# A change to a kernel

A Trainium2 kernel in raw Bass. Each change is traced through the code before it is run; then its result is given, and at the end why.

## The reference

~~~python
import numpy as np
import jax
import jax.numpy as jnp
def _softmax(x, axis=-1):
    return jax.nn.softmax(x, axis=axis)
def _gelu(x):
    return jax.nn.gelu(x, approximate=True)
def _silu(x):
    return jax.nn.silu(x)
def _sigmoid(x):
    return jax.nn.sigmoid(x)
def _layernorm(x, axis=-1, eps=1e-05):
    m = jnp.mean(x, axis=axis, keepdims=True)
    v = jnp.var(x, axis=axis, keepdims=True)
    return (x - m) / jnp.sqrt(v + eps)
def _scatter_add(tgt, idx, src, axis=0):
    return tgt.at[idx].add(src)
def _segment_sum(src, seg, n):
    return jax.ops.segment_sum(src, seg, n)
kernel_name = 'mk_adj_preln_d1_adj_r2_1bcdfb'
def setup_inputs(seed: int=0):
    np.random.seed(seed)
    _w = jnp.asarray
    def _rec_inputs():
        import jax
        import jax.numpy as jnp
        _gk = jax.random.key(seed)
        x = 7.22e-05 + 1 * jax.random.normal(jax.random.fold_in(_gk, 1), (64, 128, 1024), jnp.float32)
        _a = jax.random.bernoulli(jax.random.fold_in(_gk, 2), 0.015625, (128, 128))
        _a = jnp.logical_or(_a, jnp.swapaxes(_a, -1, -2))
        _a = jnp.logical_or(_a, jnp.eye(128, dtype=bool))
        _af = _a.astype(jnp.float32)
        _af = _af * jax.random.uniform(jax.random.fold_in(_gk, 3), (128, 128), jnp.float32, 0.05, 0.27663)
        adj = _af
        return (x, adj)
    x, adj = _rec_inputs()
    def _L0_gnn_setup():
        import jax, jax.numpy as jnp
        import numpy as np
        N, B, T = (1024, 16, 128)
        key = jax.random.key(seed)
        k1, k2, k3, k4 = jax.random.split(key, 4)
        x = jax.random.normal(k1, (B, T, N), dtype=jnp.float32)
        weight = jax.random.normal(k2, (T, T), dtype=jnp.float32) * (1.0 / np.sqrt(T))
        bias = jax.random.normal(k3, (T,), dtype=jnp.float32) * 0.01
        u = jax.random.uniform(k4, (N * N, 2), dtype=jnp.float32, minval=1e-06, maxval=1.0 - 1e-06)
        gumbel = -jnp.log(-jnp.log(u))
        return {'x': x, 'weight': weight, 'bias': bias, 'gumbel': gumbel}
    _L0_gnn_all = _L0_gnn_setup()
    _L0_gnn_in = {k: v for k, v in _L0_gnn_all.items() if k in ('bias', 'gumbel')}
    del _L0_gnn_all
    return {'x': x, 'adj': adj, 'L0_gnn_bias': _L0_gnn_in['bias'], 'L0_gnn_gumbel': _L0_gnn_in['gumbel']}
def reference(x, adj, L0_gnn_bias, L0_gnn_gumbel):
    import jax
    import jax.numpy as jnp
    def _L0_gnn_ref(x, weight, bias, gumbel):
        import jax, jax.numpy as jnp
        import numpy as np
        N, B, T = (1024, 16, 128)
        xp = jnp.transpose(x, (2, 0, 1))
        n = xp.shape[0]
        xs = jax.lax.stop_gradient(xp)
        x_avg = xs.mean(axis=1)
        x_norm = x_avg / jnp.maximum(jnp.linalg.norm(x_avg, axis=-1, keepdims=True), 1e-12)
        sim = (x_norm @ x_norm.T + 1.0) * 0.5
        sim_flat = sim.reshape(-1)
        score0 = sim_flat + gumbel[:, 0]
        score1 = 1.0 - sim_flat + gumbel[:, 1]
        adj = (score0 > score1).astype(xp.dtype).reshape(n, n)
        adj_sym = jnp.clip(adj + adj.T, 0.0, 1.0)
        nmask = jnp.clip(adj_sym + jnp.eye(n, dtype=xp.dtype), 0.0, 1.0)
        common = nmask @ nmask.T
        max_common = common.max()
        valid = adj_sym * (common > 1.0).astype(xp.dtype) > 0
        struct = jnp.where(valid, common / max_common * common, 0.0)
        W = adj * struct
        deg = W.sum(axis=0)
        dinv = jnp.where(deg > 0, deg ** (-0.5), 0.0)
        Wn = dinv[:, None] * W * dinv[None, :]
        xw = jnp.einsum('nbt,to->nbo', xp, weight)
        out = jnp.einsum('sd,sbt->dbt', Wn, xw) + bias
        return jnp.transpose(out, (1, 2, 0))
    h = jnp.maximum(_layernorm(x, axis=-1), 0.0)
    x = x + _L0_gnn_ref(h, adj, L0_gnn_bias, L0_gnn_gumbel)
    return x
_drawn_inputs = setup_inputs
def setup_inputs(seed=0):
    import zlib
    import numpy as np
    out = dict(_drawn_inputs(seed))
    spreads = {}
    factors = {'L0_gnn_bias': 6.086, 'L0_gnn_gumbel': 8.0}
    for name, (base, spread) in spreads.items():
        noise = np.random.default_rng([zlib.crc32(name.encode()), seed]).standard_normal(out[name].shape)
        drawn = base * np.exp(spread * noise) if base else spread * noise
        out[name] = jnp.asarray(drawn.astype(out[name].dtype))
    for name, factor in factors.items():
        out[name] = (out[name] * factor).astype(out[name].dtype)
    return out
~~~

## The kernel

This version passes the check below. Parts that the changes do not touch are left out, as marked.

~~~python
from contextlib import ExitStack
import concourse.bass as bass
from concourse import mybir
def bass_preln_graph_layer(
    nc: bass.Bass,
    x: bass.AP,
    adj: bass.AP,
    bias: bass.AP,
    gumbel: bass.AP,
    out: bass.AP,
):
    fp32 = mybir.dt.float32
    fp16 = mybir.dt.float16
    bf16 = mybir.dt.bfloat16
    int32 = mybir.dt.int32
    ALU = mybir.AluOpType
    ACT = mybir.ActivationFunctionType
    AX = mybir.AxisListType
    B, T, N = x.shape
    P = 128
    NB = N // P
    HALF = 512
    GROUPS = B // 4
    STREAMED = 3
    G_RING = 6
    LN_EPS = 1e-5
    NORM_EPS = 1e-12
    W_TOP = 2.0 ** 9
    H_UP = 2.0 ** 10
    B_UP = 2.0 ** 12
    C_DOWN = 1.0 / 8
    A_ONE = C_DOWN ** 2
    TINY = 1e-18
    EXPONENT = 0x7F800000
    def entry(g, k):
        return g if k == STREAMED else GROUPS + STREAMED * g + k
    PIECES = [(i, 0, N) for i in range(NB - 1)] + [(NB - 1, 0, HALF), (NB - 1, HALF, N)]
    gumbel_block = gumbel.rearrange("(i p j) c -> i p (j c)", p=P, j=N)
    ctx = ExitStack()
    with ctx:
        def sb(name, shape, dt=fp32):
            return ctx.enter_context(nc.sbuf_tensor(name, shape, dt))
        def sem(name):
            return ctx.enter_context(nc.semaphore(name))
# ... lines 45 to 48 left out
        hring = sb("hring", [P, STREAMED, N])
        adj_m = sb("adj_m", [P, NB, N], fp16)
        nm_m = sb("nm_m", [P, NB, N], fp16)
        gout = sb("gout", [P, 4, N])
        rs_row = sb("rs_row", [P, N])
# ... lines 54 to 70 left out
        x_sq = xring[:, 6, :]
        diag_n = xring[:, 7, :]
        xw_uf = xw_u[:, :, :, :].rearrange("p k a n -> p (k a n)").bitcast(fp32)
        a_hi = adj_m
        a_lo = goutf.bitcast(fp16).rearrange("p (a n) -> p a n", n=N)
        h32_first = [xw_uf[:, N:2 * N], xw_uf[:, 2 * N:3 * N], rs_row[:, :]]
        h32_later = [region_a[:, k, :] for k in range(STREAMED)]
        h16 = [hring[:, k, :].bitcast(fp16).rearrange("p (a n) -> p a n", n=N) for k in range(STREAMED)]
        diag_c = gout[:, 1, 0:HALF].bitcast(bf16)
        diag_r = gout[:, 2, :]
        ones_b = gout[:, 3, 0:P // 2].bitcast(bf16)
        w_in = gout[:, 3, 0:P]
        w_t = gout[:, 3, P:2 * P]
        w_s = sb("w_s", [P, P])
        w16 = sb("w16", [P, 2, P], fp16)
        ones16 = sb("ones16", [P, 2], fp16)
        ident = sb("ident", [P, P])
        ident16 = sb("ident16", [P, P], fp16)
        ones = sb("ones", [P, P])
        bias_c = sb("bias_c", [P, 1])
        l1 = sb("l1", [P, 1])
        w_pow = sb("w_pow", [P, 1])
        w_up = sb("w_up", [P, 1])
        w_back = sb("w_back", [P, 1])
        stats = sb("stats", [P, 2, 4, 2, 6])
        mv = sb("mv", [P, 2, 4, 2])
        ve4 = sb("ve4", [P, 2, 4])
        sd = sb("sd", [P, 2, 4])
        y0 = sb("y0", [P, 2, 4])
        nt = sb("nt", [P, 2, 4])
        rstd = sb("rstd", [P, 2, 4])
        nmr = sb("nmr", [P, 2, 4])
        threes = sb("threes", [P, 4])
        zeros = sb("zeros", [P, 4])
        wait_pad = sb("wait_pad", [P, 1])
        col_v = sb("col_v", [P, NB])
        col_s = sb("col_s", [P, NB])
# ... lines 108 to 111 left out
        dinv_up = sb("dinv_up", [P, NB])
        dinv16 = sb("dinv16", [P, NB], fp16)
        s_col = sb("s_col", [P, NB])
        c_col = sb("c_col", [P, NB])
        r_col = sb("r_col", [P, NB])
        psum = ctx.enter_context(nc.psum_tensor("psum", [P, 8 * HALF], fp32))
        big = [psum[:, 0:N], psum[:, N:2 * N]]
        xwp = [psum[:, 2 * N:3 * N], psum[:, 3 * N:4 * N]]
        sum_ps = big[0]
        wt_ps = big[1][:, 0:P]
        ws_ps = big[1][:, HALF:HALF + P]
        norm_ps = big[1][:, 0:NB]
        deg_ps = xwp[0][:, 0:NB]
        s_ps = xwp[0][:, HALF:HALF + NB]
        c_ps = xwp[0]
        r_ps = xwp[0]
        sym_ps = big + xwp
        consts = sem("consts")
        w_loaded = sem("w_loaded")
        bias_loaded = sem("bias_loaded")
        w_turned = sem("w_turned")
        w_scaled = sem("w_scaled")
        w_back_turned = sem("w_back_turned")
        w_ready = sem("w_ready")
        x_loaded = [sem(f"x_loaded{s}") for s in range(16)]
        g_loaded = [sem(f"g_loaded{s}") for s in range(G_RING)]
        dve_step = sem("dve_step")
        pool_step = sem("pool_step")
        stats_made = sem("stats_made")
        mv_made = sem("mv_made")
        ve_made = sem("ve_made")
        sd_made = sem("sd_made")
        y0_made = sem("y0_made")
        rstd_made = sem("rstd_made")
        h_made = sem("h_made")
        h_used = sem("h_used")
        pool_added = sem("pool_added")
        xw_done = sem("xw_done")
        hi_made = sem("hi_made")
        lo_made = sem("lo_made")
        xsum_made = sem("xsum_made")
        sq_made = sem("sq_made")
        norm_done = sem("norm_done")
        normv_made = sem("normv_made")
        norms_made = sem("norms_made")
        diagn_made = sem("diagn_made")
        rnrow_done = sem("rnrow_done")
        xnrm_made = sem("xnrm_made")
        sim_done = sem("sim_done")
        simh_made = sem("simh_made")
        onem_made = sem("onem_made")
        score0_made = sem("score0_made")
        score1_made = sem("score1_made")
        adj_made = sem("adj_made")
        sym_done = sem("sym_done")
        nm_even = sem("nm_even")
        nm_odd = sem("nm_odd")
        common_done = sem("common_done")
# ... lines 170 to 207 left out
        block = ctx.enter_context(nc.Block())
        def cached_xw(g, part):
            at = (g * 2 + part) * N
            return cache[:, bass.ds(at, N)]
        @block.sync
        def _(sp):
            def load_x(slot, g, k):
                sp.dma_start(x1[slot], x[entry(g, k), :, :]).then_inc(x_loaded[slot], 16)
            def load_gumbel(i):
                sp.dma_start(gum[i % G_RING], gumbel_block[i, :, :]).then_inc(g_loaded[i % G_RING], 16)
# ... lines 218 to 246 left out
            def store(g, k):
                sp.wait_ge(out_made, 4 * g + (k + 1))
                sp.dma_start(out[entry(g, k), :, :], gout[:, k, :]).then_inc(out_stored[k], 16)
            with sp.Fori(0, GROUPS // 2 - 1) as it:
                for s in range(8):
                    store(it * 2 + s // 4, s % 4)
                    load_x(s, it * 2 + (s // 4 + 2), s % 4)
            for s in range(8):
                store(GROUPS - 2 + s // 4, s % 4)
            for k in range(4):
                sp.wait_ge(out_stored[k], 16 * GROUPS)
        @block.gpsimd
        def _(pool):
            step = [0]
            def link(ins):
                step[0] += 1
                ins.then_inc(pool_step, 1)
                pool.wait_ge(pool_step, step[0])
            link(nc.gpsimd.memset(ident[:, :], 0.0))
            link(nc.gpsimd.affine_select(out=ident[:, :], in_=ident[:, :], compare_op=ALU.not_equal, fill=1.0,
                                         base=0, pattern=[[-1, P]], channel_multiplier=1))
            nc.gpsimd.tensor_copy(ident16[:, :], ident[:, :]).then_inc(consts, 1)
            link(nc.gpsimd.memset(ones16[:, :], 1.0))
            nc.gpsimd.memset(ones[:, :], 1.0).then_inc(consts, 1)
            link(nc.gpsimd.memset(threes[:, :], 3.0))
            link(nc.gpsimd.memset(zeros[:, :], 0.0))
            nc.gpsimd.memset(pool_sum, 0.0).then_inc(pool_added, 1)
            def newton(q, kk, y_ready, count, signal, base):
                pool.wait_ge(y_ready, count)
                y, v, t, r, m = y0[:, q, 0:kk], ve4[:, q, 0:kk], nt[:, q, 0:kk], rstd[:, q, 0:kk], nmr[:, q, 0:kk]
                nc.gpsimd.tensor_tensor(t, y, y, ALU.mult).then_inc(pool_step, 1)
                pool.wait_ge(pool_step, base + 1)
                nc.gpsimd.tensor_tensor(t, t, v, ALU.mult).then_inc(pool_step, 1)
                pool.wait_ge(pool_step, base + 2)
                nc.gpsimd.tensor_tensor(t, threes[:, 0:kk], t, ALU.subtract).then_inc(pool_step, 1)
                pool.wait_ge(pool_step, base + 3)
                nc.gpsimd.tensor_tensor(r, y, t, ALU.mult).then_inc(pool_step, 1)
                pool.wait_ge(pool_step, base + 4)
                nc.gpsimd.tensor_tensor(m, mv[:, q, 0:kk, 0], r, ALU.mult).then_inc(pool_step, 1)
                pool.wait_ge(pool_step, base + 5)
                nc.gpsimd.tensor_tensor(m, zeros[:, 0:kk], m, ALU.subtract).then_inc(signal, 1)
            base1 = step[0]
            def add(it, u, k):
                pool.wait_ge(h_made, it * 16 + (4 * u + k + 1))
                pool.wait_ge(pool_added, it * 8 + (2 * u + k + 1))
                nc.gpsimd.tensor_tensor(pool_sum, pool_sum, h1[(4 * u + k) % 8], ALU.add).then_inc(pool_added, 1)
            def pass1(it, first):
                for u in range(4):
                    newton(u % 2, 4, y0_made, it * 4 + (u + 1), rstd_made, it * 20 + (base1 + 5 * u))
                    if not (first and u == 0):
                        add(*((it, u - 1) if u else (it - 1, 3)), 1)
                    add(it, u, 0)
            pass1(0, True)
            with pool.Fori(1, GROUPS // 4) as it:
                pass1(it, False)
            add(GROUPS // 4 - 1, 3, 1)
            for i in range(NB):
                pool.wait_ge(onem_made, i + 1)
                pool.wait_ge(g_loaded[i % G_RING], 16 * (i // G_RING + 1))
                if i >= 2:
                    pool.wait_ge(adj_made, i - 1)
                nc.gpsimd.tensor_tensor(score1[i % 2], one_m[i % 2], gum[i % G_RING][:, 1:2 * N:2],
                                        ALU.add).then_inc(score1_made, 1)
            base2 = base1 + 5 * GROUPS
            newton(0, STREAMED, p_y0, 1, p_rstd, base2)
            for i in range(NB - 1):
                pool.wait_ge(ahi_made, i + 1)
                nc.gpsimd.tensor_tensor(a_lo[:, i, :], a_m[:, i, :], a_hi[:, i, :],
                                        ALU.subtract).then_inc(alo_pool, 1)
            pool.wait_ge(deg_done, 1)
            nc.gpsimd.memset(ones_b, 1.0).then_inc(onesb_made, 1)
            pool.wait_ge(rcol_made, 1)
            for j in range(NB):
                last = nc.gpsimd.tensor_tensor(diag_r[:, j * P:(j + 1) * P], ident[:, :],
                                               r_col[:, j:j + 1].to_broadcast([P, P]), ALU.mult)
            last.then_inc(diagr_made, 1)
            for i in range(0, NB, 2):
                pool.wait_ge(bhi_made, i + 1)
                nc.gpsimd.tensor_tensor(b_lo[:, i, :], a_m[:, i, :], b_hi[:, i, :],
                                        ALU.subtract).then_inc(blo_pool, 1)
            with pool.Fori(1, GROUPS) as g:
                newton(0, STREAMED, p_y0, g + 1, p_rstd, g * 5 + base2)
        @block.scalar
        def _(act):
            def normalise(x_tile, h_tile, q, k, signal):
                ins = nc.scalar.activation(h_tile, x_tile, ACT.Relu, bias=nmr[:, q, k:k + 1],
                                           scale=rstd[:, q, k:k + 1])
                if signal is not None:
                    ins.then_inc(signal, 1)
            def root(q, kk, signal):
                nc.scalar.activation(sd[:, q, 0:kk], ve4[:, q, 0:kk], ACT.Sqrt).then_inc(signal, 1)
            def hi_cached(g, u):
                act.wait_ge(xw_done, g + 1)
                nc.scalar.activation(cached_xw(g, 0), xwp[u], ACT.Copy).then_inc(hi_made, 1)
            act.wait_ge(ve_made, 1)
            root(0, 4, sd_made)
            def pass1(it, first, last):
                for u in range(4):
                    g = it * 4 + u
                    act.wait_ge(rstd_made, g + 1)
                    for k in range(4):
                        if not (first and u < 2):
                            if k < 2:
                                act.wait_ge(pool_added, g * 2 + (k - 2))
                            else:
                                act.wait_ge(h_used if k == 2 else xw_done, g * 2 - 3 if k == 2 else g - 1)
                        normalise(x1[4 * u + k], h1[(4 * u + k) % 8], u % 2, k, h_made)
                    if not (last and u == 3):
                        act.wait_ge(ve_made, g + 2)
                        root((u + 1) % 2, 4, sd_made)
                    if not (first and u == 0):
                        hi_cached(g - 1, (u + 1) % 2)
            pass1(0, True, False)
            with act.Fori(1, GROUPS // 4 - 1) as it:
                pass1(it, False, False)
            pass1(GROUPS // 4 - 1, False, True)
            act.wait_ge(xsum_made, 1)
            nc.scalar.activation(x_sq, x_sum, ACT.Square).then_inc(sq_made, 1)
            hi_cached(GROUPS - 1, 1)
            act.wait_ge(normv_made, 1)
            nc.scalar.activation(col_s[:, :], col_v[:, :], ACT.Sqrt).then_inc(norms_made, 1)
            for i in range(NB):
                act.wait_ge(sim_done, i + 1)
                if i >= 2:
                    act.wait_ge(score0_made, i - 1)
                nc.scalar.activation(sim_h[i % 2], big[i % 2], ACT.Copy, scale=0.5, bias=0.5).then_inc(simh_made, 1)
                act.wait_ge(simh_made, i + 1)
                if i >= 2:
                    act.wait_ge(score1_made, i - 1)
                nc.scalar.activation(one_m[i % 2], sim_h[i % 2], ACT.Copy, scale=-1.0, bias=1.0).then_inc(onem_made, 1)
            for i in range(0, NB, 2):
                act.wait_ge(sym_done, i + 1)
                nc.scalar.activation(nm_m[:, i, :], sym_ps[i % 4], ACT.Sign).then_inc(nm_even, 1)
            def normalise_streamed(x_tile, h32, k):
                normalise(x_tile, h32, 0, k, None)
                normalise(x_tile, h16[k][:, 0, :], 0, k, p_h)
            def high_a(p):
                i, c0, c1 = PIECES[p]
                act.wait_ge(a_made, p + 1)
                nc.scalar.activation(a_hi[:, i, c0:c1], a_m[:, i, c0:c1], ACT.Copy).then_inc(ahi_made, 1)
            for p, (i, c0, c1) in enumerate(PIECES):
                act.wait_ge(common_done, p + 1)
                nc.scalar.activation(a_m[:, i, c0:c1], big[i % 2][:, c0:c1], ACT.Square,
                                     scale=C_DOWN).then_inc(sq_common, 1)
# ... lines 391 to 393 left out
                if i == 0:
                    act.wait_ge(p_ve, 1)
                    root(0, STREAMED, p_sd)
                if i >= 1:
                    high_a(i - 1)
                    k = (i - 1) // 2
                    if i == 1:
                        act.wait_ge(p_rstd, 1)
                    if i % 2 == 1 and k < STREAMED:
                        normalise(x1[k], h32_first[k], 0, k, None)
                    elif k < STREAMED:
                        normalise(x1[k], h16[k][:, 0, :], 0, k, p_h)
            high_a(len(PIECES) - 1)
            def hi_streamed(n, k, src=xwp[1]):
                act.wait_ge(p_xw, n + 1)
                nc.scalar.activation(xw_u[:, k, 0, :], src, ACT.Copy, scale=1.0 / H_UP).then_inc(p_hi, 1)
            hi_streamed(0, 0)
            act.wait_ge(degv_made, 1)
            nc.scalar.activation(col_s[:, :], col_v[:, :], ACT.Sqrt).then_inc(degs_made, 1)
            hi_streamed(1, 1, big[0])
            for i in range(NB):
                act.wait_ge(b_made, i + 1)
                nc.scalar.activation(b_hi[:, i, :], a_m[:, i, :], ACT.Copy).then_inc(bhi_made, 1)
            hi_streamed(2, 2)
            act.wait_ge(rrow_done, 1)
            nc.scalar.activation(rs_row[:, :], r_ps, ACT.Copy).then_inc(rrow_made, 1)
            def pass2(it, us):
                for u in us:
                    g = it * 2 + u
                    act.wait_ge(p_ve, g + 2)
                    root(0, STREAMED, p_sd)
                    act.wait_ge(p_rstd, g + 2)
                    for k in range(STREAMED):
                        act.wait_ge(p_xw, g * 3 + (k + 1))
                        normalise_streamed(x1[4 * ((u + 1) % 2) + k], h32_later[k], k)
                    for k in range(STREAMED):
                        act.wait_ge(main_done, g * 4 + (k + 1))
                        hi_streamed(g * 3 + (k + 3), k)
            with act.Fori(0, GROUPS // 2 - 1) as it:
                pass2(it, (0, 1))
            pass2(GROUPS // 2 - 1, (0,))
        @block.vector
        def _(dve):
            step = [0]
            def link(ins):
                step[0] += 1
                ins.then_inc(dve_step, 1)
                dve.wait_ge(dve_step, step[0])
            def moments(x_tile, q, k, signal):
                nc.vector.bn_stats(stats[:, q, k, 0, :], x_tile[:, 0:HALF])
                nc.vector.bn_stats(stats[:, q, k, 1, :], x_tile[:, HALF:N]).then_inc(signal, 1)
            def variance(q, kk, up, stats_sem, n_stats, mv_sem, n_mv, ve_sem):
                dve.wait_ge(stats_sem, n_stats)
                nc.vector.memset(wait_pad[:, :], 0.0)
                for k in range(kk):
                    last = nc.vector.bn_aggr(mv[:, q, k, :], stats[:, q, k, :, :])
                last.then_inc(mv_sem, 1)
                dve.wait_ge(mv_sem, n_mv)
                nc.vector.tensor_scalar(ve4[:, q, 0:kk], mv[:, q, 0:kk, 1], LN_EPS, 4.0 / up ** 2, ALU.add,
                                        ALU.mult).then_inc(ve_sem, 1)
            def lo_cached(g, u):
                dve.wait_ge(hi_made, g + 1)
                nc.vector.tensor_tensor(cached_xw(g, 1), xwp[u], cached_xw(g, 0), ALU.subtract).then_inc(lo_made, 1)
            def tile_moments(it, u, k):
                dve.wait_ge(x_loaded[4 * u + k], it * 16 + 16)
                moments(x1[4 * u + k], u % 2, k, stats_made)
            for k in range(4):
                tile_moments(0, 0, k)
            variance(0, 4, 1.0, stats_made, 4, mv_made, 1, ve_made)
            dve.wait_ge(w_turned, 1)
            link(nc.vector.tensor_reduce(l1[:, :], wt_ps, AX.X, ALU.add, apply_absolute_value=True))
            link(nc.vector.tensor_scalar(l1[:, :], l1[:, :], 1e-30, None, ALU.max))
            link(nc.vector.tensor_scalar(w_pow[:, :].bitcast(int32), l1[:, :].bitcast(int32), EXPONENT, None,
                                         ALU.bitwise_and))
            link(nc.vector.reciprocal(w_up[:, :], w_pow[:, :]))
            link(nc.vector.tensor_scalar(w_up[:, :], w_up[:, :], W_TOP, None, ALU.mult))
            link(nc.vector.tensor_scalar(w_back[:, :], w_pow[:, :], 1.0 / W_TOP, None, ALU.mult))
            nc.vector.tensor_scalar(w_t, wt_ps, w_up[:, 0:1], None, ALU.mult).then_inc(w_scaled, 1)
            dve.wait_ge(w_back_turned, 1)
            link(nc.vector.tensor_copy(w_s[:, :], ws_ps))
            link(nc.vector.tensor_copy(w16[:, 0, :], w_s[:, :]))
            nc.vector.tensor_tensor(w16[:, 1, :], w_s[:, :], w16[:, 0, :], ALU.subtract).then_inc(w_ready, 1)
            def pass1(it, first, last):
                for u in range(4):
                    g = it * 4 + u
                    more = not (last and u == 3)
                    nxt = (it, u + 1) if u < 3 else (it + 1, 0)
                    if more:
                        tile_moments(*nxt, 0)
                    dve.wait_ge(sd_made, g + 1)
                    nc.vector.reciprocal(y0[:, u % 2, :], sd[:, u % 2, :]).then_inc(y0_made, 1)
                    if more:
                        for k in range(1, 4):
                            tile_moments(*nxt, k)
                    if not (first and u < 2):
                        lo_cached(g - 2, u % 2)
                    if more:
                        variance((u + 1) % 2, 4, 1.0, stats_made, g * 4 + 8, mv_made, g + 2, ve_made)
            pass1(0, True, False)
            with dve.Fori(1, GROUPS // 4 - 1) as it:
                pass1(it, False, False)
            pass1(GROUPS // 4 - 1, False, True)
            dve.wait_ge(h_used, 2 * GROUPS)
            dve.wait_ge(pool_added, 2 * GROUPS + 1)
            nc.vector.tensor_tensor(x_sum, sum_ps, pool_sum, ALU.add).then_inc(xsum_made, 1)
            def refine(v, y):
                link(nc.vector.tensor_tensor(col_t[:, :], y, y, ALU.mult))
                link(nc.vector.tensor_tensor(col_t[:, :], col_t[:, :], v, ALU.mult))
                link(nc.vector.tensor_scalar(col_t[:, :], col_t[:, :], -0.5, 1.5, ALU.mult, ALU.add))
                link(nc.vector.tensor_tensor(y, y, col_t[:, :], ALU.mult))
            dve.wait_ge(norm_done, 1)
            nc.vector.tensor_copy(col_v[:, :], norm_ps).then_inc(normv_made, 1)
            dve.wait_ge(norms_made, 1)
            link(nc.vector.tensor_scalar(col_y[:, :], col_s[:, :], TINY, None, ALU.max))
            link(nc.vector.reciprocal(rnorm[:, :], col_y[:, :]))
            dve.wait_ge(normv_made, 1)
            refine(col_v[:, :], rnorm[:, :])
            link(nc.vector.tensor_scalar(rnorm[:, :], rnorm[:, :], 1.0 / (B * NORM_EPS), None, ALU.min))
            for j in range(NB):
                last = nc.vector.tensor_scalar(diag_n[:, j * P:(j + 1) * P], ident[:, :], rnorm[:, j:j + 1], None,
                                               ALU.mult)
            last.then_inc(diagn_made, 1)
            lo_cached(GROUPS - 2, 0)
            lo_cached(GROUPS - 1, 1)
            dve.wait_ge(rnrow_done, 1)
            dve.wait_ge(xsum_made, 1)
            nc.vector.tensor_tensor(x_nrm, x_sum, big[1], ALU.mult).then_inc(xnrm_made, 1)
            def make_score0(i):
                dve.wait_ge(simh_made, i + 1)
                dve.wait_ge(g_loaded[i % G_RING], 16 * (i // G_RING + 1))
                if i >= 2:
                    dve.wait_ge(adj_made, i - 1)
                nc.vector.tensor_tensor(score0[i % 2], sim_h[i % 2], gum[i % G_RING][:, 0:2 * N:2],
                                        ALU.add).then_inc(score0_made, 1)
# ... lines 528 to 538 left out
            def streamed_moments(q, nth, k, signal):
                dve.wait_ge(x_loaded[4 * q + k], nth * 16 + (LOADS1 + 16))
                moments(x1[4 * q + k], 0, k, signal)
# ... lines 542 to 544 left out
            def low_h(n, h32, k):
                dve.wait_ge(p_h, n + 1)
                nc.vector.tensor_tensor(h16[k][:, 1, :], h32, h16[k][:, 0, :], ALU.subtract).then_inc(p_hlo, 1)
            def low_a(p):
                i, c0, c1 = PIECES[p]
                dve.wait_ge(ahi_made, p + 1)
                nc.vector.tensor_tensor(a_lo[:, i, c0:c1], a_m[:, i, c0:c1], a_hi[:, i, c0:c1],
                                        ALU.subtract).then_inc(alo_dve, 1)
            for p, (i, c0, c1) in enumerate(PIECES):
                dve.wait_ge(sq_common, p + 1)
# ... lines 555 to 575 left out
            nc.vector.scalar_tensor_tensor(out=dinv[:, :], in0=col_v[:, :], scalar=0.0, in1=dinv[:, :],
                                           op0=ALU.is_gt, op1=ALU.mult).then_inc(dinv_made, 1)
            def lo_streamed(n, k, src=xwp[1]):
                dve.wait_ge(p_hi, n + 1)
                nc.vector.scalar_tensor_tensor(out=xw_u[:, k, 1, :], in0=src, scalar=1.0 / H_UP,
                                               in1=xw_u[:, k, 0, :], op0=ALU.mult, op1=ALU.subtract).then_inc(p_lo, 1)
            dve.wait_ge(dinv_made, 1)
            nc.vector.tensor_copy(dinv16[:, :], dinv[:, :]).then_inc(dinv16_made, 1)
            link(nc.vector.tensor_scalar(dinv_up[:, :], dinv[:, :], B_UP, None, ALU.mult))
            lo_streamed(0, 0)
            def prepare(u, nth, g):
                for k in range(STREAMED):
                    streamed_moments((u + 1) % 2, nth, k, p_stats)
                variance(0, STREAMED, H_UP, p_stats, g * 3 + 6, p_mv, g + 2, p_ve)
# ... lines 590 to 606 left out
            for i in range(1, NB, 2):
                dve.wait_ge(bhi_made, i + 1)
                nc.vector.tensor_tensor(b_lo[:, i, :], a_m[:, i, :], b_hi[:, i, :],
                                        ALU.subtract).then_inc(blo_dve, 1)
            prepare(0, 0, 0)
            lo_streamed(2, 2)
            dve.wait_ge(bias_loaded, 16)
            dve.wait_ge(rrow_made, 1)
            def finish(it, s, first):
                g, k = it * 2 + s // 4, s % 4
                dve.wait_ge(main_done, g * 4 + (k + 1))
                if not (first and s < 4):
                    dve.wait_ge(out_stored[k], g * 16)
                nc.vector.scalar_tensor_tensor(out=gout[:, k, :], in0=big[k % 2], scalar=w_back[:, 0:1],
                                               in1=rs_row[:, :], op0=ALU.mult, op1=ALU.mult).then_inc(scaled, 1)
                dve.wait_ge(x_loaded[s], it * 16 + (LOADS1 + 16))
                dve.wait_ge(scaled, g * 4 + (k + 1))
                nc.vector.scalar_tensor_tensor(out=gout[:, k, :], in0=gout[:, k, :], scalar=bias_c[:, 0:1],
                                               in1=x1[s], op0=ALU.add, op1=ALU.add).then_inc(out_made, 1)
            def pass2(it, first, last):
                for u in range(2):
                    g = it * 2 + u
                    more = not (last and u == 1)
                    if more:
                        if not (first and u == 0):
                            prepare(u, it if u == 0 else it + 1, g)
                        dve.wait_ge(p_sd, g + 2)
                        nc.vector.reciprocal(y0[:, 0, 0:STREAMED], sd[:, 0, 0:STREAMED]).then_inc(p_y0, 1)
                    for k in range(4):
                        finish(it, 4 * u + k, first)
                        if more and k == 0:
                            for kk in range(STREAMED):
                                low_h(g * 3 + (kk + 3), h32_later[kk], kk)
                        if more and k >= 1:
                            lo_streamed(g * 3 + (k + 2), k - 1)
            pass2(0, True, False)
            with dve.Fori(1, GROUPS // 2 - 1) as it:
                pass2(it, False, False)
            pass2(GROUPS // 2 - 1, False, True)
        @block.tensor
        def _(pe):
            pe.wait_ge(consts, 2)
            pe.wait_ge(w_loaded, 16)
            nc.tensor.transpose(wt_ps, w_in, ident[:, :]).then_inc(w_turned, 1)
            pe.wait_ge(w_scaled, 1)
            nc.tensor.transpose(ws_ps, w_t, ident[:, :]).then_inc(w_back_turned, 1)
            pe.wait_ge(w_ready, 1)
            def make_xw(dst, h_tile, signal):
                for j in range(NB):
                    mm = nc.tensor.matmul(dst[:, j * P:(j + 1) * P], h_tile[:, j * P:(j + 1) * P], w_s[:, :],
                                          start=True, stop=True)
                mm.then_inc(signal, 1)
            def pass1(it, first, last):
                for u in range(4):
                    g = it * 4 + u
                    for k in (2, 3):
                        h_tile = h1[(4 * u + k) % 8]
                        pe.wait_ge(h_made, g * 4 + (k + 1))
                        for c in range(0, N, HALF):
                            mm = nc.tensor.matmul(sum_ps[:, c:c + HALF], ident[:, :], h_tile[:, c:c + HALF],
                                                  start=(first and u == 0 and k == 2),
                                                  stop=(last and u == 3 and k == 3), skip_group_check=True)
                        mm.then_inc(h_used, 1)
                    if not (first and u < 2):
                        pe.wait_ge(lo_made, g - 1)
                    make_xw(xwp[u % 2], h_tile, xw_done)
            pass1(0, True, False)
            with pe.Fori(1, GROUPS // 4 - 1) as it:
                pass1(it, False, False)
            pass1(GROUPS // 4 - 1, False, True)
            def spread(dst, diag, ready, signal):
                pe.wait_ge(ready, 1)
                for j in range(NB):
                    mm = nc.tensor.matmul(dst[:, j * P:(j + 1) * P], ones[:, :], diag[:, j * P:(j + 1) * P],
                                          start=True, stop=True)
                mm.then_inc(signal, 1)
            pe.wait_ge(sq_made, 1)
            for j in range(NB):
                mm = nc.tensor.matmul(norm_ps[:, j:j + 1], x_sq[:, j * P:(j + 1) * P], ones[:, 0:1],
                                      start=True, stop=True)
            mm.then_inc(norm_done, 1)
            spread(big[1], diag_n, diagn_made, rnrow_done)
            pe.wait_ge(xnrm_made, 1)
            for i in range(NB):
                if i >= 2:
                    pe.wait_ge(simh_made, i - 1)
                for c in range(0, N, HALF):
                    mm = nc.tensor.matmul(big[i % 2][:, c:c + HALF], x_nrm[:, i * P:(i + 1) * P],
                                          x_nrm[:, c:c + HALF], start=True, stop=True)
                mm.then_inc(sim_done, 1)
            pe.wait_ge(adj_made, NB)
            pe.wait_ge(simh_made, NB)
            pe.wait_ge(lo_made, GROUPS)
            for i in range(NB):
                if i >= 4:
                    pe.wait_ge(nm_odd if i % 2 else nm_even, i // 2 - 1)
                dst = sym_ps[i % 4]
                for c in range(0, N, HALF):
                    nc.tensor.matmul(dst[:, c:c + HALF], ident16[:, :], adj_m[:, i, c:c + HALF],
                                     start=True, stop=False, skip_group_check=True)
                for j in range(NB):
                    nc.tensor.matmul(dst[:, j * P:(j + 1) * P], adj_m[:, j, i * P:(i + 1) * P], ident16[:, :],
                                     start=False, stop=False, skip_group_check=True)
                nc.tensor.matmul(dst[:, i * P:(i + 1) * P], ident16[:, :], ident16[:, :],
                                 start=False, stop=True, skip_group_check=True).then_inc(sym_done, 1)
            def degree(p):
                i, c0, c1 = PIECES[p]
                pe.wait_ge(alo_pool if i < NB - 1 else alo_dve, i + 1 if i < NB - 1 else p - (NB - 2))
                for part in (a_hi, a_lo):
                    for j in range(c0 // P, c1 // P):
                        mm = nc.tensor.matmul(deg_ps[:, j:j + 1], part[:, i, j * P:(j + 1) * P], ones16[:, 0:1],
                                              start=(i == 0 and j == 0 and part is a_hi),
                                              stop=(i == NB - 1 and part is a_lo), skip_group_check=True)
                return mm
            pe.wait_ge(nm_even, 3)
            for i, c0, c1 in PIECES:
                if i >= 2:
                    pe.wait_ge(sq_common, i - 1)
                for kb in range(NB):
                    if i == 0:
                        pe.wait_ge(nm_odd if kb % 2 else nm_even, kb // 2 + 1)
                    for c in range(c0, c1, HALF):
                        mm = nc.tensor.matmul(big[i % 2][:, c:c + HALF], nm_m[:, kb, i * P:(i + 1) * P],
                                              nm_m[:, kb, c:c + HALF], start=(kb == 0), stop=(kb == NB - 1))
                mm.then_inc(common_done, 1)
                if i >= 3 and c0 == 0:
                    degree(i - 3)
            def xw_streamed(n, k, n_out, dst=xwp[1]):
                pe.wait_ge(p_hlo, n + 1)
                if n_out is not None:
                    pe.wait_ge(p_lo, n_out)
                pairs = ((0, 0), (0, 1), (1, 0))
                for j in range(NB):
                    for a, b in pairs:
                        mm = nc.tensor.matmul(dst[:, j * P:(j + 1) * P], h16[k][:, a, j * P:(j + 1) * P],
                                              w16[:, b, :], start=((a, b) == pairs[0]), stop=((a, b) == pairs[-1]))
                mm.then_inc(p_xw, 1)
            degree(NB - 3)
            xw_streamed(0, 0, None)
# ... lines 746 to 751 left out
            for j in range(NB):
                for i in range(NB):
                    mm = nc.tensor.matmul(s_ps[:, j:j + 1], a_hi[:, i, j * P:(j + 1) * P], dinv16[:, i:i + 1],
                                          start=(i == 0), stop=(i == NB - 1))
            mm.then_inc(s_done, 1)
            pe.wait_ge(onesb_made, 1)
            for j in range(NB):
                pe.wait_ge(diagc_made, j + 1)
                mm = nc.tensor.matmul(c_ps[:, j * P:(j + 1) * P], ones_b, diag_c[:, j * P:(j + 1) * P],
                                      start=True, stop=True)
            mm.then_inc(crow_done, 1)
            xw_streamed(2, 2, 1)
            pe.wait_ge(p_lo, 2)
# ... lines 765 to 774 left out
            for k in (0, 1):
                for j in range(NB):
                    if k == 0:
                        pe.wait_ge(blo_dve if j % 2 else blo_pool, j // 2 + 1)
                    for c in range(0, N, HALF):
                        mm = nc.tensor.matmul(big[k][:, c:c + HALF], xw_u[:, k, 0, j * P:(j + 1) * P],
                                              b_lo[:, j, c:c + HALF], start=False, stop=(j == NB - 1))
                mm.then_inc(main_done, 1)
            def node_product(k, hi, lo):
                dst = big[k % 2]
                for j in range(NB):
                    for xw, parts in ((hi, (b_hi, b_lo)), (lo, (b_hi,))):
                        for part in parts:
                            for c in range(0, N, HALF):
                                mm = nc.tensor.matmul(dst[:, c:c + HALF], xw[:, j * P:(j + 1) * P],
                                                      part[:, j, c:c + HALF],
                                                      start=(j == 0 and xw is hi and part is b_hi),
                                                      stop=(j == NB - 1 and xw is lo))
                mm.then_inc(main_done, 1)
            def pass2(it, first, last):
                for u in range(2):
                    g = it * 2 + u
# ... lines 797 to 810 left out
_INS = ['x', 'adj', 'L0_gnn_bias', 'L0_gnn_gumbel']
_OUTS = [((64, 128, 1024), 'float32')]
def kernel(**inputs):
# ... lines 814 to 819 left out
    for name in _INS:
        a = _np.ascontiguousarray(inputs[name])
        arrays[f"in_{name}_dram"] = a
        args.append(nc.dram_tensor(f"in_{name}_dram", a.shape, _mybir.dt.from_np(a.dtype), kind="ExternalInput").ap())
    for i, (shape, dtype) in enumerate(_OUTS):
        dt = _mybir.dt.from_np(_np.dtype(dtype))
        args.append(nc.dram_tensor(f"out_{i}_dram", shape, dt, kind="ExternalOutput").ap())
# ... lines 827 to 831 left out
~~~

## The check

Each version is built for the chip and then run in the instruction-level simulator with its race detector on. The run must end, and the outputs must be finite and agree with the reference within bounds. A version can fail by a data race, a semaphore race, a deadlock, NaN or inf, wrong values, a read of memory that it has not written, or a refusal by the build. The simulator fills memory that was never written with NaN and refuses most reads of bytes that still belong to an earlier tile.

## Change 1, to the kernel above

~~~diff
--- before.py
+++ after.py
@@ -86,6 +86,7 @@
         ones16 = sb("ones16", [P, 2], fp16)
         ident = sb("ident", [P, P])
         ident16 = sb("ident16", [P, P], fp16)
+        minus16 = sb("minus16", [P, P], fp16)
         ones = sb("ones", [P, P])
         bias_c = sb("bias_c", [P, 1])
         l1 = sb("l1", [P, 1])
@@ -148,7 +149,9 @@
         pool_added = sem("pool_added")
         xw_done = sem("xw_done")
         hi_made = sem("hi_made")
-        lo_made = sem("lo_made")
+        hi_taken = sem("hi_taken")
+        lo_dve = sem("lo_dve")
+        lo_act = sem("lo_act")
         xsum_made = sem("xsum_made")
         sq_made = sem("sq_made")
         norm_done = sem("norm_done")
@@ -267,6 +270,9 @@
                                          base=0, pattern=[[-1, P]], channel_multiplier=1))
             nc.gpsimd.tensor_copy(ident16[:, :], ident[:, :]).then_inc(consts, 1)
             link(nc.gpsimd.memset(ones16[:, :], 1.0))
+            link(nc.gpsimd.memset(minus16[:, :], 0.0))
+            link(nc.gpsimd.affine_select(out=minus16[:, :], in_=minus16[:, :], compare_op=ALU.not_equal, fill=-1.0,
+                                         base=0, pattern=[[-1, P]], channel_multiplier=1))
             nc.gpsimd.memset(ones[:, :], 1.0).then_inc(consts, 1)
             link(nc.gpsimd.memset(threes[:, :], 3.0))
             link(nc.gpsimd.memset(zeros[:, :], 0.0))
@@ -338,6 +344,8 @@
             def hi_cached(g, u):
                 act.wait_ge(xw_done, g + 1)
                 nc.scalar.activation(cached_xw(g, 0), xwp[u], ACT.Copy).then_inc(hi_made, 1)
+            def lo_odd(g):
+                nc.scalar.activation(cached_xw(g, 1), xwp[1], ACT.Copy).then_inc(lo_act, 1)
             act.wait_ge(ve_made, 1)
             root(0, 4, sd_made)
             def pass1(it, first, last):
@@ -350,10 +358,13 @@
                                 act.wait_ge(pool_added, g * 2 + (k - 2))
                             else:
                                 act.wait_ge(h_used if k == 2 else xw_done, g * 2 - 3 if k == 2 else g - 1)
+                        if k == 3 and not (last and u == 3):
+                            act.wait_ge(ve_made, g + 2)
+                            root((u + 1) % 2, 4, sd_made)
+                        if k == 2 and u % 2 == 1 and not (first and u == 1):
+                            act.wait_ge(hi_taken, it * 2 + (u - 1) // 2)
+                            lo_odd(g - 2)
                         normalise(x1[4 * u + k], h1[(4 * u + k) % 8], u % 2, k, h_made)
-                    if not (last and u == 3):
-                        act.wait_ge(ve_made, g + 2)
-                        root((u + 1) % 2, 4, sd_made)
                     if not (first and u == 0):
                         hi_cached(g - 1, (u + 1) % 2)
             pass1(0, True, False)
@@ -453,7 +464,7 @@
                                         ALU.mult).then_inc(ve_sem, 1)
             def lo_cached(g, u):
                 dve.wait_ge(hi_made, g + 1)
-                nc.vector.tensor_tensor(cached_xw(g, 1), xwp[u], cached_xw(g, 0), ALU.subtract).then_inc(lo_made, 1)
+                nc.vector.tensor_tensor(cached_xw(g, 1), xwp[u], cached_xw(g, 0), ALU.subtract).then_inc(lo_dve, 1)
             def tile_moments(it, u, k):
                 dve.wait_ge(x_loaded[4 * u + k], it * 16 + 16)
                 moments(x1[4 * u + k], u % 2, k, stats_made)
@@ -485,8 +496,8 @@
                     if more:
                         for k in range(1, 4):
                             tile_moments(*nxt, k)
-                    if not (first and u < 2):
-                        lo_cached(g - 2, u % 2)
+                    if u % 2 == 0 and not (first and u == 0):
+                        lo_cached(g - 2, 0)
                     if more:
                         variance((u + 1) % 2, 4, 1.0, stats_made, g * 4 + 8, mv_made, g + 2, ve_made)
             pass1(0, True, False)
@@ -654,7 +665,7 @@
             def make_xw(dst, h_tile, signal):
                 for j in range(NB):
                     mm = nc.tensor.matmul(dst[:, j * P:(j + 1) * P], h_tile[:, j * P:(j + 1) * P], w_s[:, :],
-                                          start=True, stop=True)
+                                          start=(j * P % HALF == 0), stop=False, skip_group_check=True)
                 mm.then_inc(signal, 1)
             def pass1(it, first, last):
                 for u in range(4):
@@ -667,8 +678,15 @@
                                                   start=(first and u == 0 and k == 2),
                                                   stop=(last and u == 3 and k == 3), skip_group_check=True)
                         mm.then_inc(h_used, 1)
+                    if u % 2 == 0 and not (first and u == 0):
+                        pe.wait_ge(hi_made, g)
+                        for c in range(0, N, HALF):
+                            mm = nc.tensor.matmul(xwp[1][:, c:c + HALF], minus16[:, :],
+                                                  cached_xw(g - 1, 0)[:, c:c + HALF],
+                                                  start=False, stop=True, skip_group_check=True)
+                        mm.then_inc(hi_taken, 1)
                     if not (first and u < 2):
-                        pe.wait_ge(lo_made, g - 1)
+                        pe.wait_ge(lo_act if u % 2 else lo_dve, it * 2 + u // 2)
                     make_xw(xwp[u % 2], h_tile, xw_done)
             pass1(0, True, False)
             with pe.Fori(1, GROUPS // 4 - 1) as it:
@@ -696,7 +714,7 @@
                 mm.then_inc(sim_done, 1)
             pe.wait_ge(adj_made, NB)
             pe.wait_ge(simh_made, NB)
-            pe.wait_ge(lo_made, GROUPS)
+            pe.wait_ge(lo_dve, GROUPS // 2 + 1)
             for i in range(NB):
                 if i >= 4:
                     pe.wait_ge(nm_odd if i % 2 else nm_even, i // 2 - 1)
~~~

### Trace

1. Hunks in order.
 - `minus16`, [128,128] fp16, 256 bytes per partition.
 - `lo_made` becomes `lo_dve` and `lo_act`; `hi_taken` is new.
 - Pool fills `minus16` with two linked instructions.
 - ACT gains `lo_odd(g)`: `xwp[1]` (banks 6, 7) into `cached_xw(g, 1)`.
 - ACT pass1: `root` moves before the k = 3 normalise; `lo_odd(g - 2)` precedes the k = 2 normalise at odd u.
 - DVE `lo_cached` signals `lo_dve` and runs in pass1 only at even u.
 - PE `make_xw`: `start` only at j = 0 and 4, `stop=False`, group check skipped.
 - PE pass1: at even u, `minus16` times `cached_xw(g - 1, 0)` accumulates into `xwp[1]`; the waits before `make_xw` change.
 - PE before the symmetric product: `lo_dve >= GROUPS // 2 + 1`.

2. `minus16`: who writes it before PE reads it? Pool runs memset 0.0 and then affine_select with fill -1.0, each followed by its own `pool.wait_ge(pool_step, ...)`. The `ones` memset that brings `consts` to 2 is issued only after both are complete, and PE begins with `pe.wait_ge(consts, 2)`. The pattern is the identity's with the sign turned, so the tile is -I. The two extra links raise `step[0]` after the memsets from 5 to 7. `base1 = step[0]` is read afterwards and `base2` derives from it, so newton's counts shift along.

3. Space. 256 bytes are added. The big buffers and their aliases are partly left out, so the total cannot be formed, and only a small risk of refusal remains.

4. `make_xw` bits. Each j writes 128 fp32 columns, four to a bank. At j = 0 `start` is true and, by the Trainium skill's PSUM page, clears the bits of the whole 2 KiB bank on the written quadrants (all four here). Blocks 1, 2, 3 have `start=False` and meet clear bits, so they overwrite. At j = 4, 512 % 512 = 0, so the second bank is cleared likewise. Had every block kept `start=True`, block 3's clear would have wiped the bits of blocks 0 to 2 and the later -hi would overwrite them; the new condition avoids that. All 512 columns of each bank end with bits set.

5. Does anything touch those bits between `make_xw(g-1)` on `xwp[1]` and the subtraction in group g? PE issues only `sum_ps` matmuls, banks 0 and 1. ACT's read changes no bits. The subtraction has `start=False`, so PSUM becomes xw - hi. The product -1 times a half-width hi is exact, and hi is the rounding of xw, so the remainder matches the old DVE subtraction. The off-diagonal zeros add nothing for finite values. The cache's dtype is in left-out lines; it holds a rounded hi half, and `node_product`'s operand `xw` is sliced the same way, so two non-fp32 operands are expected. Each matmul writes 512 fp32 columns, one bank.

6. Can reading with `stop=False` be a problem? In the symmetric product `stop=True` covers just the 128 columns of block i, so the other bank of `sym_ps[i % 4]` never gets a stop, yet ACT reads both. The skill's PSUM page says last_mm has no observable effect and that a synchronised read of a partial sum is allowed. With `skip_group_check=True` in `make_xw`, as in the symmetric product, the read stands.

7. Counts, with GROUPS = 16 and g = 0..15.
 - PE takes at g = 2, 4, ..., 14 after `hi_made >= g`. The g-th `hi_made` is group g-1's, which orders both the cache write and ACT's read of banks 6, 7 before PE's write. `hi_taken` reaches 7.
 - ACT g = 3: waits `hi_taken >= 0*2+1 = 1`, evacuates group 1. g = 5: waits 2, group 3, taken at g = 4. g = 15: waits 3*2+1 = 7, group 13, taken at g = 14. `lo_act` ends at 7.
 - PE `make_xw` on `xwp[1]`: g = 3 waits `lo_act >= 1`; g = 5 waits 2; g = 15 waits 7. Each equals the evacuation of group g-2.
 - DVE even: g = 2 handles group 0 and g = 14 handles group 12, seven in all. PE at g = 2 waits `lo_dve >= 1`, g = 4 waits 2, g = 14 waits 7.
 - g = 1 needs no wait, and PE's guard `first and u < 2` agrees in effect with those on ACT (`first and u == 1`) and DVE (`first and u == 0`).

8. The tail: group 15 is never taken by PE. ACT's `hi_cached(GROUPS - 1, 1)` then DVE's `lo_cached(GROUPS - 1, 1)` subtract in the old way from the untouched xw, after `hi_made >= 16`. With `lo_cached(GROUPS - 2, 0)` `lo_dve` reaches 9 = 16 // 2 + 1, which PE awaits before the symmetric product overwrites `xwp`. Later PE reads of the lo halves of groups 1, 3, ..., 13 are covered by `lo_act >= 7` at g = 15.

9. Deadlock around the new edges? ACT in g = 3 waits `hi_taken >= 1` before its k = 2 normalise. PE in g = 2 needs h of group 2 and `hi_made >= 2`, both from ACT's iteration 2; the take stands before PE's `lo_dve` wait and `make_xw`. PE in g = 3 then waits `h_made` for k = 2 and 3, which ACT issues after `lo_odd`. ACT's end-of-iteration `hi_cached(2)` needs `make_xw(2)`, needing `lo_dve >= 1`, that is DVE iteration 2, whose `sd_made >= 3` came from ACT iteration 1 and `hi_made >= 1` from ACT iteration 1. Nothing closes a circle. A middle trip, g = 8: ACT's k = 3 waits `xw_done >= 7`; `make_xw(6)` needs `lo_dve >= 3`, DVE iteration 6. This also resolves.

10. Moved `root`. In iteration g it waits `ve_made >= g + 2`, produced by DVE iteration g, which needs only `sd_made >= g + 1` and, at even u, `hi_made >= g - 1`; both come from ACT iteration g-1. Does the earlier root free newton(g+1) to overwrite `rstd`/`nmr` still read? It writes parity (g+1) % 2, last read by normalises of g-1, all earlier on ACT's strict FIFO than this root. The k = 3 normalise still pending reads the other parity.

11. The removed DVE wait at odd u: `hi_made >= g - 1` went with `lo_cached`. Did it guard `variance`, which overwrites `mv` and `ve4` of parity (g+1) % 2 while newton(g-1) may read them? DVE has passed `sd_made >= g + 1`, the root of group g, issued on ACT in iteration g-1 after `act.wait_ge(rstd_made, g)`. That count is newton(g-1)'s last instruction, so the guard survives. `y0` parity g is protected by the same chain. `sd` parity (g+1) % 2 was read by DVE's reciprocal of g-1, whose `y0_made` precedes that `rstd_made`.

12. PSUM banks: while PE subtracts in banks 6, 7, DVE works in 4, 5 (group g-2, even) and ACT is past its hi read. While ACT runs `lo_odd`, PE is held from banks 6, 7 by `lo_act`; `sum_ps` lies in 0, 1. ACT's `hi_cached` on banks 4, 5 and DVE's read of the same group are ordered by `hi_made`. Each semaphore has a single incrementing engine.

13. Weighing: no fault was found. The riskiest access is PE's accumulating write of -hi into `xwp[1]`; `pe.wait_ge(hi_made, g)` closes it on one side and `act.wait_ge(hi_taken, it * 2 + (u - 1) // 2)` on the other, with `start=(j * P % HALF == 0)` keeping the bits right. What remains open is the unseen space total and the cache's dtype. The forecast is that the version passes.

Verdict before the run: it passes the check (chance of passing: 86 in 100).

### Result

The version passed the check.

## Why change 1 passed

A near version gave wrong values:

~~~text
output 0 (64, 128, 1024): relative error 8.514e-02 (under 2e-2 is asked for); farthest at (9, 85, 359): 1.9092779159545898 for 2.545807361602783
~~~

From that version to this one:

~~~diff
--- before.py
+++ after.py
@@ -359,5 +359,5 @@
                             else:
                                 act.wait_ge(h_used if k == 2 else xw_done, g * 2 - 3 if k == 2 else g - 1)
-                        if k == 2 and not (last and u == 3):
+                        if k == 3 and not (last and u == 3):
                             act.wait_ge(ve_made, g + 2)
                             root((u + 1) % 2, 4, sd_made)
@@ -666,5 +666,5 @@
                 for j in range(NB):
                     mm = nc.tensor.matmul(dst[:, j * P:(j + 1) * P], h_tile[:, j * P:(j + 1) * P], w_s[:, :],
-                                          start=True, stop=True)
+                                          start=(j * P % HALF == 0), stop=False, skip_group_check=True)
                 mm.then_inc(signal, 1)
             def pass1(it, first, last):
@@ -679,7 +679,4 @@
                                                   stop=(last and u == 3 and k == 3), skip_group_check=True)
                         mm.then_inc(h_used, 1)
-                    if not (first and u < 2):
-                        pe.wait_ge(lo_act if u % 2 else lo_dve, it * 2 + u // 2)
-                    make_xw(xwp[u % 2], h_tile, xw_done)
                     if u % 2 == 0 and not (first and u == 0):
                         pe.wait_ge(hi_made, g)
@@ -689,4 +686,7 @@
                                                   start=False, stop=True, skip_group_check=True)
                         mm.then_inc(hi_taken, 1)
+                    if not (first and u < 2):
+                        pe.wait_ge(lo_act if u % 2 else lo_dve, it * 2 + u // 2)
+                    make_xw(xwp[u % 2], h_tile, xw_done)
             pass1(0, True, False)
             with pe.Fori(1, GROUPS // 4 - 1) as it:
~~~

The new subtraction adds -hi onto the product with `start=False`, so every column of `xwp[1]` must still have its has_written bit set. The line that ensures this is `start=(j * P % HALF == 0), stop=False, skip_group_check=True`. `start` is true only at j = 0 and j = 4, once per 2 KiB bank. The other blocks find clear bits, overwrite and set them.

The rule is in the Trainium skill's PSUM page: a first matmul clears the bits of the whole bank on the quadrants written, not just those of its own columns, and raises no error.

The near version had `start=True, stop=True` for each 128-column block. Blocks 1 to 3 each cleared the earlier blocks' bits, leaving only the last block of each bank set. The -hi product then overwrote three blocks of four, so their "lo" became -hi and cancelled hi in the second pass. The result is finite and wrong, as the message shows. Its farthest point lies in entry 9, which `entry(g, k)` gives to group 9, tile `STREAMED`. That is an odd group, whose lo comes from `lo_odd`.

The moved take does not explain the values. At even u, `make_xw` writes `xwp[0]`, banks 4 and 5, while the take writes banks 6 and 7. The earlier `root` changes no operand.

On a chip. No chip run of this version is shown, and a pass in the simulator leaves that open.

The trace in hindsight. The forecast was right. Step 4 decided it and named the fault that the near run shows; step 5 checked that nothing clears the bits before the take. The counts recompute: seven takes, `lo_act` 7, `lo_dve` 9.

Step 10 is false in "needs only `sd_made >= g + 1`". DVE's iteration also waits for `x_loaded[4 * u + k]` in `tile_moments`, and for `stats_made` and `mv_made` in `variance`.

Step 5 guessed the cache's dtype and step 3 could not total the space, both on left-out lines. The pass settles that the build accepts them. The loads behind `x_loaded` are partly left out, and the run ended without a deadlock.

To carry over. When a change makes a later matmul accumulate onto PSUM that several column-block matmuls filled on the same quadrants, check that `start` is set only on the first block written in each 2 KiB bank. Per-block starts are harmless only while nothing accumulates onto a block after another block's start in the same bank on the same quadrants.
